# A change to a kernel

A Trainium2 kernel in Tile. Each change is traced through the code before it is run; then its result is given, and at the end why.

## The inputs

The reference program's inputs, by name, type and shape:

~~~text
L0_attn_x: float32 [4, 1024, 256]
L0_attn_w_qkv: float32 [768, 256]
L0_attn_w_proj: float32 [256, 256]
L0_attn_b_proj: float32 [256]
L0_attn_q_gamma: float32 [16]
L0_attn_q_beta: float32 [16]
L0_attn_k_gamma: float32 [16]
L0_attn_k_beta: float32 [16]
L0_ffn_w_gate: int32 [768, 256]
L0_ffn_w_up: int32 [768, 256]
L0_ffn_w_down: int32 [256, 768]
L1_attn_w_qkv: float32 [256, 768]
L1_attn_w_out: float32 [256, 256]
L1_attn_head_scales: float32 [8]
L1_ffn_norm_weight: float32 [256]
L1_ffn_router_weight: float32 [16, 256]
L1_ffn_router_bias: float32 [16]
L1_ffn_fc1_weight: float32 [12, 1024, 256]
L1_ffn_fc1_bias: float32 [12, 1024]
L1_ffn_fc2_weight: float32 [12, 256, 1024]
L1_ffn_fc2_bias: float32 [12, 256]
L1_ffn_constant_vectors: float32 [2, 256]
~~~

## The kernel

This version passes the check below. Parts that the changes do not touch are left out, as marked.

~~~python
from contextlib import ExitStack
import numpy as np
import concourse.bass as bass
import concourse.tile as tile
from concourse import mybir
from concourse._compat import with_exitstack
from concourse.masks import make_identity
F32 = mybir.dt.float32
BF16 = mybir.dt.bfloat16
I32 = mybir.dt.int32
AF = mybir.ActivationFunctionType
ALU = mybir.AluOpType
# ... lines 13 to 15 left out
P = 128
B, S, C = 4, 1024, 256
N = B * S
NT = N // P
TB = S // P
# ... lines 21 to 23 left out
FF1, E, EM, CAP = 1024, 16, 12, 512
ECH = CAP // P
NSLOT = EM * CAP
ROW = C + 4
NEG = -1.0e30
@with_exitstack
def postln_layers_kernel(ctx: ExitStack, tc: tile.TileContext, a: dict, out: bass.AP):
    nc = tc.nc
    const = ctx.enter_context(tc.tile_pool(name="const", bufs=1))
    dram = ctx.enter_context(tc.tile_pool(name="dram", bufs=1, space=DRAM))
    ident = const.tile([P, P], F32, name="ident")
    make_identity(nc, ident)
    mask_w = const.tile([P, 512], BF16, name="mask_w")
    nc.gpsimd.memset(mask_w, 0.0)
    nc.gpsimd.affine_select(
# ... lines 39 to 41 left out
        compare_op=ALU.is_ge,
        fill=NEG,
        base=0,
        channel_multiplier=1,
    )
    masked = const.tile([P, 512], BF16, name="masked")
    neg_half = const.tile([P, 1], F32, name="neg_half")
    nc.gpsimd.memset(neg_half, -0.5)
    ident_h = const.tile([P, P], BF16, name="ident_h")
    nc.vector.tensor_copy(ident_h, ident)
    ones_h = const.tile([P, P], BF16, name="ones_h")
    nc.gpsimd.memset(ones_h, 1.0)
    disp_d = dram.tile([NSLOT + 2 * N, ROW], F32, name="disp_d")
    acc_d = dram.tile([N + CAP, C], F32, name="acc_d")
    acc_rows = acc_d[0:N, :].rearrange("(p t) d -> p t d", t=NT)
    before = const.tile([P, P], F32, name="before")
    nc.gpsimd.memset(before, 1.0)
    nc.gpsimd.affine_select(
        out=before, in_=before, pattern=[[1, P]], compare_op=ALU.is_gt, fill=0.0, base=0, channel_multiplier=-1
    )
    ones = const.tile([P, P], F32, name="ones")
    nc.gpsimd.memset(ones, 1.0)
    eidx_i = const.tile([P, E], I32, name="eidx_i")
    nc.gpsimd.iota(eidx_i, pattern=[[1, E]], base=-E, channel_multiplier=0)
    eidx = const.tile([P, E], F32, name="eidx")
    nc.vector.tensor_copy(eidx, eidx_i)
    tok_i = const.tile([P, NT], I32, name="tok_i")
    nc.gpsimd.iota(tok_i, pattern=[[1, NT]], base=0, channel_multiplier=NT)
    none_f = const.tile([P, 2, NT], F32, name="none_f")
    for k in range(2):
        nc.vector.tensor_scalar_add(none_f[:, k], tok_i, float(NSLOT + k * N))
# ... lines 73 to 84 stand in the diff
        nc.gpsimd.tensor_scalar(rs, var, 1e-5, None, ALU.add)
        nc.gpsimd.tensor_tensor(rs, rs, neg_half.to_broadcast([P, n]), ALU.pow)
        return rs
    def normalise(x, mean, rs):
        nc.vector.tensor_scalar(x, x, mean, rs, ALU.subtract, ALU.mult)
    with ExitStack() as main:
        ps_s = main.enter_context(tc.tile_pool(name="ps_s", bufs=6, space=PSUM))
        ps_av = main.enter_context(tc.tile_pool(name="ps_av", bufs=1, space=PSUM))
        ps_m = main.enter_context(tc.tile_pool(name="ps_m", bufs=1, space=PSUM))
        wp = main.enter_context(tc.tile_pool(name="wp", bufs=1))
        act = main.enter_context(tc.tile_pool(name="act", bufs=1))
        only_first = ExitStack()
        fa = only_first.enter_context(tc.tile_pool(name="fa", bufs=1, side="right"))
        ordered = ExitStack()
# ... lines 99 to 101 left out
        def later(n, fn):
            due.append((now_at[0] + n, fn))
        def tick():
            now_at[0] += 1
            run = [f for at, f in due if at <= now_at[0]]
# ... lines 107 to 112 left out
        def bank(name, big):
            if big:
                return ps_s.tile([P, 512], F32, tag="s", name=name)
            return ps_m.tile([P, 512], F32, tag="m", name=name)
        def load_xin(b, j, name):
            t = fa.tile([P, 2, 256], F32, tag="xin", bufs=2, name=f"xin{name}_{b}_{j}")
            lo = b * S + j * 256
            nc.sync.dma_start(t, a["xT"][:, lo : lo + 256].rearrange("(c p) n -> p c n", p=P))
            return t
        w0 = fa.tile([P, 2, 3 * C], F32, name="w0")
# ... lines 123 to 133 left out
        cosT = fa.tile([P, TB, D0], F32, tag="tmp", bufs=1, name="cosT")
        nc.scalar.dma_start(cosT, a["cos"].rearrange("(t p) d -> p t d", p=P))
        sinT = act.tile([P, TB, D0], F32, tag="q1", bufs=G1, name="sinT")
# ... lines 137 to 142 left out
        wsum0 = act.tile([P, 2, 16], F32, tag="hT", bufs=1, name="wsum0")
        def centre(pr):
            w4 = w0[:, :, pr * 256 : (pr + 1) * 256].rearrange("p c (h d) -> p c h d", h=16)
            nc.vector.tensor_reduce(wsum0, w4, AX.X, ALU.add)
            nc.vector.tensor_scalar_mul(wsum0, wsum0, -1.0 / D0)
            nc.vector.tensor_tensor(w4, w4, wsum0.unsqueeze(3).to_broadcast([P, 2, 16, D0]), ALU.add)
# ... lines 149 to 151 left out
        gc, gs, bt = [], [], []
        for s in range(2):
            k = float(D0) ** -0.5 if s == 0 else 1.0
            c_, s_, b_ = [fa.tile([P, TB, D0], F32, name=f"rope_{n}_{s}") for n in ("gc", "gs", "bt")]
            x_ = fa.tile([P, TB, D0], F32, tag="tmpz", bufs=1, name=f"rope_x_{s}")
            for dst, vec, m in ((c_, gam, k * D0**0.5), (b_, bet, k)):
                nc.vector.tensor_tensor(dst, cosT, vec[:, s : s + 1, :].to_broadcast([P, TB, D0]), ALU.mult)
                nc.vector.tensor_scalar_mul(dst, dst, m)
            for dst, vec, m in ((s_, gam, k * D0**0.5), (x_, bet, k)):
                for to, of in swaps:
                    nc.vector.tensor_tensor(
                        dst[:, :, to], sinT[:, :, to], vec[:, s : s + 1, of].to_broadcast([P, TB, half]), ALU.mult
                    )
                nc.vector.tensor_scalar_mul(dst, dst, m)
            nc.vector.tensor_tensor(b_, b_, x_, ALU.add)
            gc.append(c_)
            gs.append(s_)
            bt.append(b_)
        tokq = []
        for i in range(2):
            tok = fa.tile([P, TB, 4, 32], F32, name=f"tokq_{i}")
            nc.gpsimd.memset(tok, 0.0)
            tokq.append(tok)
        tokk = fa.tile([P, TB, 4, 32], F32, name="tokk")
        nc.gpsimd.memset(tokk, 0.0)
        nc.gpsimd.memset(tokk[:, :, :, 16:17], 1.0)
        va0 = fa.tile([P, TB, H0, 32], F32, name="va0")
# ... lines 179 to 182 left out
        def project_qk(pr):
            b = 0
            xr = fa.tile([P, TB, 2, 8, D0], F32, tag="xr", bufs=1, name=f"xr_{b}_{pr}")
            ss = fa.tile([P, TB, 2, 8], F32, tag="ss", bufs=1, name=f"ss_{b}_{pr}")
            heads[b, pr] = (xr, ss)
            flat = ss.rearrange("p t s h -> p (t s h)")
            def roots(lo, hi):
                r = flat[:, lo:hi]
# ... lines 191 to 193 left out
            def piece(j, big):
                ps = bank(f"qk0_{b}_{pr}_{j}", big)
# ... lines 196 to 206 left out
                nc.scalar.copy(xr[:, 2 * j : 2 * j + 2].rearrange("p t s h d -> p (t s h d)"), ps)
                def sums():
                    nc.vector.tensor_reduce(
                        flat[:, j * 32 : (j + 1) * 32], sq.rearrange("p (h d) -> p h d", d=D0), AX.X, ALU.add
                    )
                if pr:
                    later(1, sums)
                    if j == 3:
                        later(2, lambda: roots(0, 128))
                else:
                    sums()
# ... lines 218 to 220 left out
        def project_v(b):
            def piece(j, big):
                xin = load_xin(b, j, "v") if b else xin0[j]
                ps = bank(f"v0_{b}_{j}", big)
# ... lines 225 to 233 left out
                nc.scalar.copy(va0[:, 2 * j : 2 * j + 2, :, 0:D0], ps.rearrange("p (t h d) -> p t h d", t=2, h=H0))
            return [lambda big, j=j: piece(j, big) for j in range(4)]
        qk_d, ss_d, v_d = {}, {}, {}
        for b in range(1, B):
            v_d[b] = dram.tile([P, TB * C], F32, name=f"v_d{b}")
            for pr in range(2):
                qk_d[b, pr] = dram.tile([P, TB * 256], F32, name=f"qk_d{b}{pr}")
                ss_d[b, pr] = dram.tile([P, TB * 16], F32, name=f"ss_d{b}{pr}")
# ... lines 242 to 246 left out
        def stash_qk(b, pr):
            kept = {}
            def piece(j, i, big):
                if (j, i) == (0, 0):
                    kept["x"] = act.tile([P, TB * 256], F32, tag="va1", bufs=1, name=f"xs_{b}_{pr}")
# ... lines 252 to 285 left out
        def load_heads(b, pr):
# ... lines 287 to 289 left out
            flat = ss.rearrange("p t s h -> p (t s h)")
# ... lines 291 to 307 left out
        class Maxima:
            def __init__(self, b, g, engines=None):
# ... lines 310 to 338 left out
                def steps():
# ... lines 340 to 350 left out
            def turn(self, s, u, big=False, name=""):
                pt = bank(f"pt{s}_{self.b}_{self.g}_{u}{name}", big)
                src = tokk if s else self.tok
# ... lines 354 to 373 left out
        class Attend:
# ... lines 375 to 405 left out
            def unload(self, qb, big=False):
                pt = bank(f"pto_{self.b}_{self.g}_{qb}", big)
# ... lines 408 to 420 left out
        xs = {}
        def load_x(b, t):
            x = act.tile([P, C], F32, tag="x", bufs=2 * TB, name=f"x_{b}_{t}")
            nc.sync.dma_start(x, a["x"][(b * TB + t) * P : (b * TB + t + 1) * P, :])
            xs[b, t] = x
            later(4, lambda x=x: nc.gpsimd.tensor_tensor(x, x, b0p, ALU.add))
        def wait(big):
            pass
        mvs, rrs, open_rows = {}, {}, set()
        def add_residual(b, t, ps, name):
            if t % 2 == 0:
                mvs[b] = act.tile([P, 2, 2], F32, tag="mv", bufs=4, name=f"mv_{name}_{b}_{t}")
            x, mv = xs[b, t], mvs[b]
            nc.vector.tensor_tensor(x, ps, x, ALU.add)
            st = act.tile([P, 6], F32, tag="bnst", bufs=4, name=f"st_{name}_{b}_{t}")
            nc.vector.bn_stats(st, x)
            nc.vector.bn_aggr(mv[:, t % 2], st)
            if t % 2:
                key = (b, t // 2)
                def root():
                    rs = inv_std(act, mv[:, :, 1], 2, f"{name}_{b}_{t}")
                    if name == "a1":
                        if t == 1:
                            rrs[b] = act.tile([P, TB], F32, tag="rr", bufs=2, name=f"rr_{b}")
                        rr = rrs[b][:, t - 1 : t + 1]
                        nc.gpsimd.tensor_tensor(rr, rs, rs, ALU.mult)
                        nc.gpsimd.tensor_tensor(rr, rr, mv[:, :, 1], ALU.mult)
                        inv_std(act, rr, 2, f"rms_{b}_{t}", rr)
                    def rows():
                        for i in range(2):
                            normalise(xs[b, t - 1 + i], mv[:, i, 0:1], rs[:, i : i + 1])
                        open_rows.discard(key)
                    later(1, rows)
                open_rows.add(key)
                later(1, root)
        def project_out(b, j, oT, w, name, big):
            ps = bank(f"pp{name}_{b}_{j}", big)
# ... lines 458 to 464 left out
        def out_project0(b):
            oTs = {}
            def turn(h, c, big):
                if c == 0:
                    oTs[h] = act.tile([P, 2, 512], F32, tag="hT", bufs=1, name=f"oTa0_{b}_{h}")
                pt = bank(f"pta0_{b}_{h}_{c}", big)
                for i in range(4):
                    nc.tensor.transpose(
                        pt[:, i * P : (i + 1) * P], oq0[b][:, 4 * h + i, c * P : (c + 1) * P], ident
                    )
                nc.scalar.copy(oTs[h][:, c, :], pt)
# ... lines 476 to 490 left out
        def turn_x(b, j, name, big):
            assert (b, j) not in open_rows
            d = act.tile([P, 2, 256], F32, tag="xT", bufs=2, name=f"xT{name}_{b}_{j}")
            pt = bank(f"ptx{name}_{b}_{j}", big)
            for c in range(2):
                for i in range(2):
                    o = (2 * c + i) * P
                    nc.tensor.transpose(pt[:, o : o + P], xs[b, 2 * j + i][:, c * P : (c + 1) * P], ident)
            nc.scalar.copy(d.rearrange("p c n -> p (c n)"), pt)
            return d
        def ffn0(b):
            xT, hT = {}, {}
            def turn(j, big):
                xT[j] = turn_x(b, j, "f", big)
            def gate_up(j, f, big):
                if f == 0:
                    hT[j] = act.tile([P, FF0 // P, 256], F32, tag="hT", bufs=1, name=f"hT_{b}_{j}")
                ps = bank(f"gu_{b}_{j}_{f}", big)
                for i, w in enumerate((wg, wu)):
# ... lines 510 to 519 left out
                nc.vector.scalar_tensor_tensor(sg, sg, 1.0, ps[:, 0:256], ALU.add, ALU.mult)
                nc.vector.tensor_tensor(hT[j][:, f, :], ps[:, 256:512], sg, ALU.mult)
            def down(j, i, big):
                dn = bank(f"dn_{b}_{j}_{i}", big)
                for f in range(FF0 // P):
                    nc.tensor.matmul(
                        dn[:, :C],
                        hT[j][:, f, i * P : (i + 1) * P],
# ... lines 528 to 531 left out
                add_residual(b, 2 * j + i, dn[:, :C], "f")
            out = [lambda big: turn(0, big)]
            for j in range(4):
                out += [lambda big, j=j, f=f: gate_up(j, f, big) for f in range(FF0 // P)]
                if j < 3:
                    out.append(lambda big, j=j: turn(j + 1, big))
# ... lines 538 to 540 left out
        def late_tile(b, shape, dt, tag, bufs, name):
            if b < B - 2:
                return act.tile(shape, dt, tag=tag, bufs=1, name=name)
            return tail.tile(shape, dt, tag=tag, bufs=bufs, name=name)
        def route(b):
# ... lines 546 to 548 left out
            def logits(j, big):
                if j == 0:
                    lgs[b] = act.tile([P, TB, E], F32, tag="lg", bufs=1, name=f"lg_{b}")
                pl = bank(f"pl_{b}_{j}", big)
                for i in range(2):
                    for c in range(2):
                        nc.tensor.matmul(
                            pl[:, i * E : (i + 1) * E],
# ... lines 557 to 561 left out
                routed.add((b, j))
                for i in range(2):
                    t = 2 * j + i
                    nc.vector.scalar_tensor_tensor(
                        lgs[b][:, t, :], pl[:, i * E : (i + 1) * E], rrs[b][:, t : t + 1], rb, ALU.mult, ALU.add
                    )
            tu, lo = [[lambda big, j=j, f=f: f(j, big) for j in range(4)] for f in (turn, logits)]
            return tu, lo
        def dispatch(b, big, part=None):
            n = TB if part is None else TB // 2
            first = 0 if part is None else part * n
            name = f"{b}" if part is None else f"{b}{'ab'[part]}"
            v = {}
            def small(key, w=n, dt=F32):
                v[key] = act.tile([P, w], dt, tag=f"v_{key}", bufs=1, name=f"{key}_{name}")
                return v[key]
            def over_e(t):
                return t.unsqueeze(2).to_broadcast([P, n, E])
            def logits():
                return lgs[b][:, first : first + n, :]
            eidx_b = eidx.unsqueeze(1).to_broadcast([P, n, E])
            rows = slice(b * TB + first, b * TB + first + n)
            def choose(k):
                assert (b, (first + n) // 2 - 1) in routed
                lg = logits()
                if k == 0:
# ... lines 588 to 594 stand in the diff
                nc.vector.tensor_tensor(o, lg, over_e(g), ALU.is_equal)
                nc.vector.tensor_tensor(o, o, eidx_b, ALU.mult)
                nc.vector.tensor_reduce(i, o, AX.X, ALU.min)
                nc.vector.tensor_tensor(o, eidx_b, over_e(i), ALU.is_equal)
                if k == 0:
                    nc.vector.scalar_tensor_tensor(lg, o, NEG, lg, ALU.mult, ALU.add)
                else:
                    nc.vector.tensor_tensor(v["w"][:, 1], g, v["g"][:, 0], ALU.subtract)
                    nc.vector.memset(v["w"][:, 0], 1.0)
                    nc.scalar.activation(v["w"][:, 1], v["w"][:, 1], AF.Exp)
            def queue():
                both, cum = v["both"], v["cum"]
                nc.vector.tensor_tensor(both, v["oh", 0], v["oh", 1], ALU.add)
# ... lines 608 to 651 stand in the diff
                    v["cv"] = fa.tile([P, 2, C], F32, tag="xin", bufs=2, name=f"cv_{name}")
                else:
# ... lines 654 to 665 stand in the diff
                    ins = nc.gpsimd.indirect_dma_start(
                        out=disp_d,
                        out_offset=bass.IndirectOffsetOnAxis(ap=v["si"][:, k, t : t + 1], axis=0),
                        in_=v["st", t // 2][:, t % 2, :],
                        in_offset=None,
                    )
# ... lines 672 to 700 stand in the diff
            def turn(j, big):
                if j == 0:
                    for g in range(G1):
                        qTs[b, g] = act.tile([P, S], F32, tag="q1", bufs=G1, name=f"qT1_{b}_{g}")
                        kTs[b, g] = act.tile([P, S], F32, tag="k1", bufs=G1, name=f"kT1_{b}_{g}")
                    va1[b] = act.tile([P, TB, C], F32, tag="va1", bufs=1, name=f"va1_{b}")
                xT[j] = turn_x(b, j, "a", big)
            def piece(j, s, big):
                ps = bank(f"p1_{b}_{j}_{s}", big)
                for i in range(2):
                    for c in range(2):
                        if s == 2:
                            lhs, rhs = xT[j][:, c, i * P : (i + 1) * P], w1v[:, c, :]
                        else:
                            lhs, rhs = (w1qf, w1k)[s][:, c, i * P : (i + 1) * P], xT[j][:, c, :]
                        nc.tensor.matmul(ps[:, i * 256 : (i + 1) * 256], lhs, rhs, start=c == 0, stop=c == 1)
                if s == 2:
                    nc.scalar.copy(va1[b][:, 2 * j : 2 * j + 2, :].rearrange("p t c -> p (t c)"), ps)
                else:
                    for g in range(G1):
                        to = (qTs, kTs)[s][b, g][:, j * 256 : (j + 1) * 256]
                        nc.scalar.copy(to, ps[:, g * 256 : (g + 1) * 256])
            out = []
            for j in range(4):
                out.append(lambda big, j=j: turn(j, big))
# ... lines 726 to 728 left out
        class Maxima1:
            def __init__(self, b, g):
                self.b, self.g = b, g
                self.part = act.tile([P, TB, 2, 4], F32, tag="part", bufs=3, name=f"part1_{b}_{g}")
                self.nmT = act.tile([P, S], BF16, tag="nmT", bufs=2, name=f"nmT_{b}_{g}")
            def unit(self, t, u):
# ... lines 735 to 747 left out
                for h in range(4):
                    part = self.part[:, t, u, h : h + 1]
                    if diag:
                        nc.vector.tensor_tensor_reduce(
                            masked[:, :n], scs[h][:, :n], mask_w[:, 512 - n :], -1.0, -NEG, ALU.add, ALU.min, part
# ... lines 753 to 755 left out
            def split(self, u):
# ... lines 757 to 760 left out
                for k in range(3):
                    nc.vector.tensor_copy(nm3[:, :, :, k], m)
                    if k < 2:
                        nc.vector.tensor_tensor(m, m, nm3[:, :, :, k], ALU.subtract)
            def turn(self, u):
                pt = ps_s.tile([P, S], BF16, tag="s", name=f"ptm_{self.b}_{self.g}_{u}")
                for i in range(4):
                    nc.tensor.transpose(
                        pt[:, i * P : (i + 1) * P], nm3[:, i].rearrange("p h d -> p (h d)"), ident_h
                    )
                nc.vector.tensor_copy(self.nmT[:, u * 512 : (u + 1) * 512], pt[:, :512])
        class Attend1:
            def __init__(self, m, oT):
                self.m, self.oT, self.b, self.g, self.pes = m, oT, m.b, m.g, {}
            def scores(self, i):
# ... lines 776 to 791 left out
                for hp in range(2):
# ... lines 793 to 795 left out
                    if kt >= 4 * qb:
                        d = pe[:, :, off : off + P]
                        nc.gpsimd.affine_select(
# ... lines 799 to 801 left out
                            compare_op=ALU.is_ge,
                            fill=0.0,
                            base=0,
                            channel_multiplier=-1,
                        )
                    pes.append(pe)
                self.pes[i] = pes
            def values(self, i):
# ... lines 810 to 816 left out
                for k, av in enumerate(self.av):
                    for h in range(4):
                        o = 32 * (4 * self.g + h)
                        nc.tensor.matmul(
                            av[32 * h : 32 * h + 32, off:],
                            ones[:, :32] if k else va1[self.b][:, kt, o : o + 32],
# ... lines 823 to 826 left out
                if kt == 4 * qb + 3:
# ... lines 828 to 831 left out
                    nc.scalar.copy(rc, self.av[1])
                    nc.scalar.copy(vs, self.av[0])
                    def divide(k):
# ... lines 835 to 837 left out
                        nc.gpsimd.tensor_tensor(to, vs[:, q], rc[:, q], ALU.mult)
# ... lines 839 to 841 left out
        oq0, oT1, ends = {}, {}, {}
        def first_units(b):
            oq0[b] = act.tile([P, TB, C], F32, tag="oq", bufs=2, name=f"oq0_{b}")
            last = None
            for g in range(G0):
                n = 4 * b + g
                at = Attend(groups[n], oq0[b])
                mx = groups.get(n + 1)
                for i in range(16):
                    for hp in range(2):
                        then = []
                        for j in range(2):
                            if mx is not None:
                                then += [at.head(i, 2 * hp + j), mx.head(i, 2 * (1 - hp) + j)]
                            elif hp == 0:
                                then += [at.head(i, 2 * j), at.head(i, 2 * j + 1)]
                        for fn in then:
                            fn()
                        if hp == 0:
                            if i > 0:
                                at.values(i - 1)
# ... lines 863 to 889 left out
        def second_units(b):
            oT1[b] = act.tile([P, G1, S], F32, tag="oq", bufs=2, name=f"oT1_{b}")
            mx = [Maxima1(b, g) for g in range(G1)]
            at = [Attend1(m, oT1[b]) for m in mx]
# ... lines 894 to 924 left out
        def weave(units, n, pieces, big, mid=(), at=0, side=(), side_at=0, rate=1):
            mid, side = list(mid), list(side)
            done, total = 0, len(pieces) + len(mid)
            for u, _ in enumerate(units):
# ... lines 929 to 932 left out
                if u >= at and mid:
# ... lines 934 to 943 left out
            for step in side:
                step()
                tick()
        def straight(pieces):
            for k, piece in enumerate(pieces):
# ... lines 949 to 963 left out
        b0p = wp.tile([P, C], F32, name="b0p")
        nc.sync.dma_start(b0p, a["b0p"].partition_broadcast(P))
        w0p = wp.tile([P, 2, C], F32, name="w0p")
        nc.sync.dma_start(w0p, a["w0p"].rearrange("(c p) f -> p c f", p=P))
        def dequant(src, name, n, scale):
            w = wp.tile([P, n, 2 * FF0 // n], F32, name=name)
            parts = []
            def load():
                wi = act.tile([P, n, 2 * FF0 // n], I32, tag="hT", bufs=1, name=f"{name}_i")
                nc.sync.dma_start(wi, a[src].rearrange("(c p) f -> p c f", p=P))
                parts.append(wi.rearrange("p c f -> p (c f)"))
# ... lines 975 to 983 left out
        w1k = wp.tile([P, 2, C], F32, name="w1k")
        nc.sync.dma_start(w1k, a["w1k"].rearrange("(c p) f -> p c f", p=P))
        w1v = wp.tile([P, 2, C], F32, name="w1v")
        nc.sync.dma_start(w1v, a["w1v"].rearrange("(c p) f -> p c f", p=P))
        w1o = wp.tile([P, 2, C], F32, name="w1o")
# ... lines 989 to 996 left out
        def geometric(c):
            if c == 0:
                nc.vector.tensor_tensor(dhs, dirs, hsc.unsqueeze(2).to_broadcast([P, H1, 3]), ALU.mult)
            nc.vector.tensor_tensor(wdir, w1q[:, c, :, 0:3], dirs, ALU.mult)
            nc.vector.tensor_reduce(wsum, wdir, AX.X, ALU.add)
            nc.vector.tensor_tensor(wdir, dhs, wsum.unsqueeze(2).to_broadcast([P, H1, 3]), ALU.mult)
            nc.vector.tensor_scalar_mul(w1q[:, c], w1q[:, c], float(D1) ** -0.5)
            nc.vector.tensor_tensor(w1q[:, c, :, 0:3], w1q[:, c, :, 0:3], wdir, ALU.add)
        wr = wp.tile([P, 2, E], F32, name="wr")
        nc.sync.dma_start(wr, a["wr"].rearrange("(c p) e -> p c e", p=P))
        rb = wp.tile([P, E], F32, name="rb")
# ... lines 1008 to 1010 left out
        nw = wp.tile([P, C], F32, name="nw")
        nc.sync.dma_start(nw, a["nw"].partition_broadcast(P))
        def router():
            nc.vector.tensor_tensor(wr, wr, nwc.unsqueeze(2).to_broadcast([P, 2, E]), ALU.mult)
        empty = {}
        def empty_slots(e):
            if e < 0:
                empty["z"] = z = act.tile([P, ECH, ROW], F32, tag="hT", bufs=1, name="empty")
                nc.gpsimd.memset(z, 0.0)
                none = act.tile([P, ECH], I32, tag="v_none", bufs=1, name="none")
                nc.gpsimd.iota(none, pattern=[[P, ECH]], base=N, channel_multiplier=1)
                nc.gpsimd.tensor_copy(z[:, :, ROW - 1].bitcast(I32), none)
            elif e < EM:
                to = disp_d[e * CAP : (e + 1) * CAP, :].rearrange("(c p) d -> p c d", p=P)
                nc.scalar.dma_start(to, empty["z"])
            else:
                rest = acc_d[N : N + CAP, :].rearrange("(c p) d -> p c d", p=P)
                based.append(nc.sync.dma_start(rest, empty["z"][:, :, 0:C]).ins)
        stash = []
        for b in range(1, B):
# ... lines 1031 to 1033 left out
        for k, i in enumerate((0, 2, 4, 6, 1, 3, 5, 7, *range(8, 16))):
# ... lines 1035 to 1053 left out
        prep = [lambda t=t: load_x(0, t) for t in range(TB)] + [lambda: geometric(0), lambda: geometric(1), router]
        prep += [lambda: empty_slots(-1)] + [lambda: None] * 3 + [lambda e=e: empty_slots(e) for e in range(EM + 1)]
        wg, steps = dequant("wg", "wg", 2, 1.0 / 127.0)
        prep += steps
        wu, steps = dequant("wu", "wu", 2, 0.5 / 127.0)
        prep += steps
        wd, steps = dequant("wd", "wd", 6, 1.0 / 127.0)
        prep += steps
        def first_end(b):
            return [lambda big: ends[b](big)] + out_project0(b)
        def second_end(b):
            tu, lo = route(b)
            out = [wait] * 3 + out_project1(b) + [wait, tu[0], wait]
            return out + [lo[0], tu[1], wait, lo[1], tu[2], wait, lo[2], tu[3], wait, lo[3]]
# ... lines 1068 to 1073 left out
        for t in range(TB):
            load_x(1, t)
        weave(first_units(1), 64, project_v(1) + first_end(0) + ffn0(0) + project1(0), False, [lambda big: load_heads(2, 0)], 30)
        for b in (1, 2):
            ffn = ffn0(b)
            ends_b = first_end(b)
            weave(
                second_units(b - 1),
                29,
                ends_b[:1] + load_v(b + 1) + [lambda big, b=b: load_heads(b + 1, 1)] + ends_b[1:] + ffn[:cut],
                True,
            )
            weave(
                first_units(b + 1),
                64,
                second_end(b - 1) + ffn[cut:] + project1(b),
                False,
# ... lines 1091 to 1097 stand in the diff
        tail = ctx.enter_context(tc.tile_pool(name="tail", bufs=1, side="right"))
        def load_expert(e, engine):
            f1 = mw.tile([P, 2, FF1], F32, tag="f1", bufs=2, name=f"f1_{e}")
            nc.sync.dma_start(f1, a["fc1"][e].rearrange("(c p) f -> p c f", p=P))
            f2 = mw.tile([P, FF1 // P, C], F32, tag="f2", bufs=2, name=f"f2_{e}")
            engine.dma_start(f2, a["fc2"][e].rearrange("(c p) f -> p c f", p=P))
            return f1, f2
        loaded = [load_expert(e, nc.sync) for e in range(2)]
        cvs = tail.tile([P, 2, C], F32, name="cvs")
        nc.sync.dma_start(cvs.rearrange("p k c -> p (k c)"), a["cv"].partition_broadcast(P))
        b1 = mw.tile([P, EM, FF1 // P], F32, name="b1")
        nc.sync.dma_start(b1.rearrange("p e f -> p (e f)"), a["b1"])
        b2 = mw.tile([P, EM, C], F32, name="b2")
        nc.sync.dma_start(b2.rearrange("p e c -> p (e c)"), a["b2"].partition_broadcast(P))
        weave(second_units(2), 29, first_end(3) + ffn0(3), True)
# ... lines 1113 to 1120 stand in the diff
            [proj[10], proj[11]],
            [proj[12], tu2[0]],
            [proj[13], proj[14]],
            [proj[15], lo2[0]],
            [tu2[1]],
            [lo2[1]],
            [tu2[2]],
            [lo2[2]],
            [tu2[3]],
# ... lines 1130 to 1148 stand in the diff
                fn()
        for _ in range(3):
            tick()
        out3[2](True)
        tick()
        out3[3](True)
        tick()
        tu[2](True)
        tick()
        lo[2](True)
# ... lines 1159 to 1205 stand in the diff
                for c in range(2):
                    nc.tensor.matmul(
                        ph[:, i * CAP : (i + 1) * CAP],
                        f1[:, c, (f + i) * P : (f + i + 1) * P],
                        dmT[:, c, :],
                        start=c == 0,
                        stop=c == 1,
                    )
            for i in range(2):
                nc.scalar.activation(
                    hT[:, f + i, :], ph[:, i * CAP : (i + 1) * CAP], AF.Gelu, bias=b1[:, e, f + i : f + i + 1]
                )
        yo = mo.tile([P, ECH, C], F32, tag="yo", bufs=2, name=f"yo_{e}")
        added.append([])
        for c in range(ECH):
            py = ps_av.tile([P, 512], F32, tag="av", name=f"py_{e}_{c}")
            for f in range(FF1 // P):
                nc.tensor.matmul(py[:, :C], hT[:, f, c * P : (c + 1) * P], f2[:, f, :], start=f == 0, stop=f == FF1 // P - 1)
            nc.vector.tensor_tensor(yo[:, c, :], py[:, :C], b2[:, e, :], ALU.add)
            nc.vector.tensor_scalar_mul(yo[:, c, :], yo[:, c, :], w[:, c : c + 1])
            ins = nc.gpsimd.indirect_dma_start(
                out=acc_d,
                out_offset=bass.IndirectOffsetOnAxis(ap=dm[:, c, C + 3 : C + 4].bitcast(I32), axis=0),
                in_=yo[:, c, :],
                in_offset=None,
                compute_op=ALU.add,
            )
            for other in added[e + 1]:
                tc.declare_no_dep(ins.ins, other, reason="different rows")
            for other in added[e] if e else based:
                tc.add_manual_dep(ins.ins, other.name, must, reason="the same rows")
            added[e + 1].append(ins.ins)
        if e + 2 < EM:
            loaded.append(load_expert(e + 2, nc.scalar))
    GRP = 4
    xo = []
    for t0 in range(0, NT, GRP):
        x = mo.tile([P, GRP, C], F32, tag="xo", bufs=NT // GRP, name=f"xo_{t0}")
        ins = nc.sync.dma_start(x, acc_rows[:, t0 : t0 + GRP, :])
        for other in added[EM]:
            tc.add_manual_dep(ins.ins, other.name, must, reason="all experts' rows")
        xo.append(x)
    done = []
    def finish(x, mv, rs, sh, t0):
        last = t0 + GRP == NT
        for t in range(GRP):
# ... lines 1252 to 1255 left out
            if t % 2 and last:
                lo = t0 + t - 1
                eng = nc.sync if t == 1 else nc.scalar
                eng.dma_start(out[lo * P : (lo + 2) * P, :].rearrange("(t p) d -> p t d", p=P), x[:, t - 1 : t + 1])
        if not last:
            nc.sync.dma_start(out[t0 * P : (t0 + GRP) * P, :].rearrange("(t p) d -> p t d", p=P), x)
    for k, x in enumerate(xo):
        t0 = k * GRP
        mv = mo.tile([P, GRP, 2], F32, tag="mvo", bufs=4, name=f"mvo_{t0}")
        for t in range(GRP):
            st = mo.tile([P, 6], F32, tag="bnst", bufs=4, name=f"st_o_{t0 + t}")
            nc.vector.bn_stats(st, x[:, t])
            nc.vector.bn_aggr(mv[:, t], st)
        rs = inv_std(mo, mv[:, :, 1], GRP, f"o_{t0}")
        sh = mo.tile([P, GRP], F32, tag="sho", bufs=4, name=f"sho_{t0}")
        nc.gpsimd.tensor_scalar(sh, mv[:, :, 0], -1.0, None, ALU.mult)
        nc.gpsimd.tensor_tensor(sh, sh, rs, ALU.mult)
        done.append((x, mv, rs, sh, t0))
# ... lines 1274 to 1276 left out
def _arrays(i):
    f = np.float32
    x = np.asarray(i["L0_attn_x"]).reshape(N, C)
# ... lines 1280 to 1287 left out
    w0 = np.concatenate([w0[:, k : k + C // 2] for k in (0, C, C // 2, C + C // 2)] + [w0[:, 2 * C :]], 1)
    arrays = {
# ... lines 1290 to 1301 left out
        "w1q": w1[:, :C],
        "w1k": w1[:, C : 2 * C],
        "w1v": w1[:, 2 * C :],
# ... lines 1305 to 1307 left out
        "nw": np.asarray(i["L1_ffn_norm_weight"]),
# ... lines 1309 to 1312 left out
        "b1": np.asarray(i["L1_ffn_fc1_bias"]).reshape(EM, FF1 // P, P).transpose(2, 0, 1).reshape(P, -1),
        "fc2": np.asarray(i["L1_ffn_fc2_weight"]).transpose(0, 2, 1),
        "b2": np.asarray(i["L1_ffn_fc2_bias"]).reshape(-1),
        "cv": np.asarray(i["L1_ffn_constant_vectors"]).reshape(-1),
    }
    return {k: np.ascontiguousarray(v) for k, v in arrays.items()}
def kernel(**inputs):
# ... lines 1320 to 1327 left out
    out = nc.dram_tensor("out_0", (N, C), F32, kind="ExternalOutput").ap()
# ... lines 1329 to 1331 left out
    return r.results[0]["out_0"].reshape(B, S, C)
~~~

## The check

Each version is built for the chip and then run in the instruction-level simulator with its race detector on. The run must end, and the outputs must be finite and agree with the reference within bounds. A version can fail by a data race, a semaphore race, a deadlock, NaN or inf, wrong values, a read of memory that it has not written, or a refusal by the build. The simulator fills memory that was never written with NaN and refuses most reads of bytes that still belong to an earlier tile. Tile gives a tile its slot at its first write; tiles of one tag take their slots in the order in which the code first writes them, while other ready work may be reordered; a deadlock over slots is found when the kernel is built.

## Change 1, to the kernel above

~~~diff
--- before.py
+++ after.py
@@ -73,12 +73,13 @@
     count = const.tile([P, E], F32, name="count")
     nc.gpsimd.memset(count, 0.0)
     spacer = const.tile([P, 1], F32, name="spacer")
-    def transpose_to(dst, src, pool, name):
+    spacer2 = const.tile([P, 1], F32, name="spacer2")
+    def transpose_to(dst, src, pool, name, copy):
         n = dst.shape[1]
         pt = pool.tile([P, 512], F32, tag="m", name=name)
         for i in range(n):
             nc.tensor.transpose(pt[:, i * P : (i + 1) * P], src(i), ident)
-        nc.any.tensor_copy(dst, pt[:, : n * P].rearrange("p (n q) -> p n q", n=n))
+        copy(dst, pt[:, : n * P].rearrange("p (n q) -> p n q", n=n))
     def inv_std(work, var, n, name, rs=None):
         if rs is None:
             rs = work.tile([P, n], F32, tag="rstd", bufs=4, name=f"rs_{name}")
@@ -588,7 +589,7 @@
                     t = late_tile(b, [P, 2, ROW], F32, "xn", 12, f"oh_{name}").rearrange("p i d -> p (i d)")
                     for i, key in enumerate((("oh", 0), ("oh", 1), "both", "cum")):
                         v[key] = t[:, i * n * E : (i + 1) * n * E].rearrange("p (t e) -> p t e", t=n)
-                    for key in ("g", "ei", "pk", "keep", "w", "step"):
+                    for key in ("g", "ei", "pk", "keep", "w", "step", "at"):
                         v[key] = act.tile([P, 2, n], F32, tag=f"v_{key}", bufs=1, name=f"{key}_{name}")
                 g, i, o = v["g"][:, k], v["ei"][:, k], v["oh", k]
                 nc.vector.tensor_reduce(g, lg, AX.X, ALU.max)
@@ -608,44 +609,48 @@
                 nc.vector.tensor_copy(cum[:, 0], count)
                 for t in range(n):
                     nc.vector.tensor_tensor(cum[:, t + 1] if t + 1 < n else count, cum[:, t], both[:, t], ALU.add)
+            def prepare():
+                ei, none = v["ei"], none_f[:, :, rows]
+                nc.vector.tensor_scalar(v["step"], ei, -float(EM), None, ALU.is_ge)
+                nc.vector.tensor_scalar(v["at"], ei, float(CAP), float(NSLOT), ALU.mult, ALU.add)
+                nc.vector.tensor_tensor(v["at"], v["at"], none, ALU.subtract)
+                v["meta"] = meta = act.tile([P, n, 4], F32, tag="v_meta", bufs=1, name=f"meta_{name}")
+                nc.vector.tensor_copy(meta[:, :, 0], ei[:, 0])
+                nc.vector.tensor_copy(meta[:, :, 3].bitcast(I32), tok_i[:, rows])
             def positions():
-                flat = v["both"].rearrange("p t e -> p (t e)")
-                pos = bank(f"pos_{name}", big)[:, : n * E]
-                nc.tensor.matmul(pos, before, flat, start=True, stop=False)
+                v["pos"] = pos = bank(f"pos_{name}", big)[:, : n * E]
+                nc.tensor.matmul(pos, before, v["both"].rearrange("p t e -> p (t e)"), start=True, stop=False)
                 nc.tensor.matmul(pos, ones, v["cum"].rearrange("p t e -> p (t e)"), start=False, stop=True)
-                nc.vector.tensor_copy(flat, pos)
+            def places():
+                nc.vector.tensor_copy(v["both"].rearrange("p t e -> p (t e)"), v["pos"])
             def slots():
-                pk, keep, w, ei, step = [v[key] for key in ("pk", "keep", "w", "ei", "step")]
+                pk, keep, w = v["pk"], v["keep"], v["w"]
+                none = none_f[:, :, rows]
                 for k, scr in enumerate((logits(), v["cum"])):
                     nc.vector.tensor_tensor(scr, v["both"], v["oh", k], ALU.mult)
                     nc.vector.tensor_reduce(pk[:, k], scr, AX.X, ALU.add)
-                none = none_f[:, :, rows]
                 nc.vector.tensor_scalar(keep, pk, float(CAP), None, ALU.is_lt)
                 nc.vector.tensor_tensor(w, w, keep, ALU.mult)
-                nc.vector.tensor_scalar(step, ei, -float(EM), None, ALU.is_ge)
-                nc.vector.tensor_tensor(keep, keep, step, ALU.mult)
-                nc.vector.scalar_tensor_tensor(pk, ei, float(CAP), pk, ALU.mult, ALU.add)
-                nc.vector.scalar_tensor_tensor(pk, pk, float(NSLOT), none, ALU.add, ALU.subtract)
+                nc.vector.tensor_tensor(keep, keep, v["step"], ALU.mult)
+                nc.vector.tensor_tensor(pk, pk, v["at"], ALU.add)
                 nc.vector.tensor_tensor(pk, pk, keep, ALU.mult)
                 v["si"] = si = act.tile([P, 2, n], I32, tag="v_si", bufs=2, name=f"si_{name}")
                 nc.vector.tensor_tensor(si, pk, none, ALU.add)
             def weights():
-                gs, gz, w = small("gs"), small("gz"), v["w"]
+                gs, gz, w, meta = small("gs"), small("gz"), v["w"], v["meta"]
                 nc.vector.tensor_tensor(gs, w[:, 0], w[:, 1], ALU.add)
                 nc.vector.tensor_scalar(gz, gs, 0.0, None, ALU.is_le)
                 nc.vector.tensor_tensor(gs, gs, gz, ALU.add)
                 nc.vector.reciprocal(gs, gs)
                 nc.vector.tensor_tensor(w, w, gs.unsqueeze(1).to_broadcast([P, 2, n]), ALU.mult)
-                v["meta"] = meta = act.tile([P, n, 4], F32, tag="v_meta", bufs=1, name=f"meta_{name}")
-                nc.vector.tensor_copy(meta[:, :, 0], v["ei"][:, 0])
                 nc.vector.tensor_tensor(meta[:, :, 1], w[:, 0], w[:, 1], ALU.subtract)
                 nc.vector.tensor_copy(meta[:, :, 2], w[:, 1])
-                nc.vector.tensor_copy(meta[:, :, 3].bitcast(I32), tok_i[:, rows])
+            def shares():
                 v["we"] = we = act.tile([P, n, 3], F32, tag="v_we", bufs=3, name=f"we_{name}")
                 wo = v["oh", 1][:, :, 1:4]
                 for k, t in enumerate((we, wo)):
                     nc.vector.tensor_tensor(
-                        t, v["oh", k][:, :, 1:4], w[:, k].unsqueeze(2).to_broadcast([P, n, 3]), ALU.mult
+                        t, v["oh", k][:, :, 1:4], v["w"][:, k].unsqueeze(2).to_broadcast([P, n, 3]), ALU.mult
                     )
                 nc.vector.tensor_tensor(we, we, wo, ALU.add)
                 if b < B - 2:
@@ -654,12 +659,17 @@
                     v["cv"] = cvs
                     return
                 nc.sync.dma_start(v["cv"].rearrange("p k c -> p (k c)"), a["cv"].partition_broadcast(P))
-            def stage(i):
-                v["st", i] = st = late_tile(b, [P, 2, ROW], F32, "xn", 12, f"row_{name}_{i}")
-                nc.vector.tensor_copy(st[:, :, C:ROW], v["meta"][:, 2 * i : 2 * i + 2, :])
-                for t in (2 * i, 2 * i + 1):
-                    r, u = st[:, t % 2, :], first + t
-                    nc.vector.scalar_tensor_tensor(r[:, 0:C], xs[b, u], rrs[b][:, u : u + 1], nw, ALU.mult, ALU.mult)
+            def staged(i):
+                if ("st", i) not in v:
+                    v["st", i] = late_tile(b, [P, 2, ROW], F32, "xn", 12, f"row_{name}_{i}")
+                return v["st", i]
+            def row(t):
+                u = first + t
+                nc.vector.scalar_tensor_tensor(
+                    staged(t // 2)[:, t % 2, 0:C], xs[b, u], rrs[b][:, u : u + 1], nw, ALU.mult, ALU.mult
+                )
+            def ends(i):
+                nc.vector.tensor_copy(staged(i)[:, :, C:ROW], v["meta"][:, 2 * i : 2 * i + 2, :])
             def send(t):
                 for k in range(2):
                     nc.gpsimd.memset(spacer, 0.0)
@@ -672,29 +682,40 @@
                     for other in sent:
                         tc.declare_no_dep(ins.ins, other, reason="different rows")
                     sent.append(ins.ins)
-            def base(t):
+            def base(t, k):
                 x, u = xs[b, first + t], first + t
-                nc.vector.scalar_tensor_tensor(
-                    x, v["st", t // 2][:, t % 2, 0:C], v["we"][:, t, 0:1], x, ALU.mult, ALU.add
+                vec = v["cv"][:, k - 1] if k else v["st", t // 2][:, t % 2, 0:C]
+                nc.vector.scalar_tensor_tensor(x, vec, v["we"][:, t, k : k + 1], x, ALU.mult, ALU.add)
+                if k == 2:
+                    based.append(nc.sync.dma_start(acc_rows[:, b * TB + u, :], x).ins)
+                    if b + 2 < B:
+                        load_x(b + 2, u)
+            def at_once(*fns):
+                return lambda: [fn() for fn in fns]
+            sends = [lambda t=t: send(t) for t in range(n)]
+            bases = [[lambda t=t, k=k: base(t, k) for k in range(3)] for t in range(n)]
+            rows_ = [lambda t=t: row(t) for t in range(n)]
+            ends_ = [lambda i=i: ends(i) for i in range(n // 2)]
+            out = [lambda: choose(0), lambda: choose(1)]
+            if b < B - 2:
+                out += [at_once(queue, prepare), at_once(positions, places), slots, at_once(weights, shares)]
+                for t in range(n):
+                    out.append(rows_[t] if t % 2 else at_once(ends_[t // 2], rows_[t]))
+                    out += [at_once(sends[t], bases[t][0]), *bases[t][1:]]
+                return out
+            steps = out + [queue, positions, prepare, places, slots, weights]
+            return steps, rows_, ends_, sends, [shares] + [fn for fns in bases for fn in fns]
+        sent, based = [], []
+        must = mybir.DependencyInfo(mybir.DependencyClass.Sync, mybir.DependencyReason.DATA)
+        def load_rows(e, dm):
+            n = ECH if e else 1
+            for c in range(0, ECH, n):
+                lo = e * CAP + c * P
+                ins = nc.sync.dma_start(
+                    dm[:, c : c + n], disp_d[lo : lo + n * P, :].rearrange("(c p) d -> p c d", p=P)
                 )
-                for k in range(2):
-                    nc.vector.scalar_tensor_tensor(
-                        x, v["cv"][:, k], v["we"][:, t, 1 + k : 2 + k], x, ALU.mult, ALU.add
-                    )
-                based.append(nc.sync.dma_start(acc_rows[:, b * TB + u, :], x).ins)
-                if b + 2 < B:
-                    load_x(b + 2, u)
-            def both_steps(t):
-                send(t)
-                base(t)
-            out = [lambda: choose(0), lambda: choose(1), queue, positions, slots, weights]
-            if b < B - 2:
-                for i in range(n // 2):
-                    out += [lambda i=i: stage(i), lambda i=i: both_steps(2 * i), lambda i=i: both_steps(2 * i + 1)]
-                return out
-            out += [lambda i=i: stage(i) for i in range(n // 2)] + [lambda t=t: send(t) for t in range(n)]
-            return out, [lambda t=t: base(t) for t in range(n)]
-        sent, based = [], []
+                for other in sent:
+                    tc.add_manual_dep(ins.ins, other.name, must, reason="rows of all tokens")
         qTs, kTs, va1 = {}, {}, {}
         def project1(b):
             xT = {}
@@ -1091,7 +1112,7 @@
                 [lambda big, b=b: load_heads(b + 2, 0)] if b + 2 < B else (),
                 30,
                 dispatch(b - 1, False),
-                30,
+                26,
             )
         only_first.close()
         mw = ctx.enter_context(tc.tile_pool(name="mw", bufs=1, side="right"))
@@ -1113,8 +1134,8 @@
         out2, (tu2, lo2) = out_project1(2), route(2)
         proj, out3, (tu, lo) = project1(3), out_project1(3), route(3)
         straight(proj[:4] + out2[:1] + proj[4:8] + out2[1:2])
-        steps2, sums2 = dispatch(2, True)
-        steps3, sums3 = dispatch(3, True, 0)
+        steps2, rows2, ends2, sends2, sums2 = dispatch(2, True)
+        steps3, rows3, ends3, sends3, sums3 = dispatch(3, True, 0)
         plan = [
             [out2[2], proj[8]],
             [out2[3], proj[9]],
@@ -1130,19 +1151,27 @@
             [lo2[3]],
         ]
         plan = [[lambda p=p: p(True) for p in ps] for ps in plan] + [[] for _ in range(17)]
-        for u, step in enumerate(steps2[:5]):
-            plan[12 + u].append(step)
-        plan[17] += steps2[5:8]
-        plan[18] += steps2[8:10]
-        for u, step in enumerate(steps2[10:]):
+        plan[12] += steps2[:1]
+        plan[13] += steps2[1:2]
+        plan[14] += steps2[2:3] + steps2[4:5]
+        plan[15] += steps2[3:4] + steps2[5:6] + rows2[:1]
+        plan[16] += steps2[6:7] + rows2[1:3]
+        plan[17] += steps2[7:8] + ends2 + sums2[:1] + rows2[3:4]
+        plan[18] += rows2[4:6]
+        plan[19] += rows2[6:8]
+        for u, step in enumerate(sends2):
             plan[18 + u].append(step)
-        for u, p in ((16, out3[0]), (17, out3[1]), (18, tu[0]), (19, lo[0]), (19, tu[1]), (20, lo[1])):
+        for u, step in enumerate(sums2[1:]):
+            plan[20 + u // 3].append(step)
+        for u, p in ((16, out3[0]), (17, out3[1]), (19, tu[0]), (20, lo[0]), (20, tu[1]), (21, lo[1])):
             plan[u].append(lambda p=p: p(True))
-        for u, step in enumerate(steps3[:5]):
-            plan[21 + u].append(step)
-        plan[26] += steps3[5:8]
-        for u in range(2):
-            plan[27 + u].append(steps3[8 + u])
+        plan[22] += steps3[:1]
+        plan[23] += steps3[1:2]
+        plan[24] += steps3[2:3] + steps3[4:5]
+        plan[25] += steps3[3:4] + steps3[5:6] + rows3[:1]
+        plan[26] += steps3[6:7] + rows3[1:3]
+        plan[27] += steps3[7:8] + ends3 + sums3[:1] + rows3[3:]
+        plan[28] += sends3[:1]
         for u, _ in enumerate(second_units(3)):
             tick()
             for fn in plan[u]:
@@ -1159,47 +1188,40 @@
         tu[3](True)
         lo[3](True)
         assert not due
-        more, sums = dispatch(3, True, 1)
-        for step in steps3[10:] + more:
+        steps, rows, ends_, sends, sums = dispatch(3, True, 1)
+        for step in sends3[1:] + steps[:5] + rows[:1] + steps[5:] + ends_ + rows[1:] + sends:
+            step()
+        nc.scalar.activation(spacer2, ones[:, 0:1], AF.Gelu)
+        dm0 = tail.tile([P, ECH, ROW], F32, name="dm0")
+        load_rows(0, dm0)
+        for step in sums3[1:] + sums:
             step()
         ordered.close()
-        for step in sums2 + sums3 + sums:
-            step()
     ps_big = ctx.enter_context(tc.tile_pool(name="ps_ph", bufs=2, space=PSUM))
     ps_av = ctx.enter_context(tc.tile_pool(name="ps_py", bufs=2, space=PSUM))
     ps_m = ctx.enter_context(tc.tile_pool(name="ps_pt", bufs=2, space=PSUM))
     mo = ctx.enter_context(tc.tile_pool(name="mo", bufs=1))
-    must = mybir.DependencyInfo(mybir.DependencyClass.Sync, mybir.DependencyReason.DATA)
-    def load_rows(e):
-        dm = mo.tile([P, ECH, ROW], F32, tag="dm", bufs=2, name=f"dm_{e}")
-        n = ECH if e else 1
-        for c in range(0, ECH, n):
-            lo = e * CAP + c * P
-            ins = nc.sync.dma_start(
-                dm[:, c : c + n], disp_d[lo : lo + n * P, :].rearrange("(c p) d -> p c d", p=P)
-            )
-            for other in sent:
-                tc.add_manual_dep(ins.ins, other.name, must, reason="rows of all tokens")
-        return dm
     added = [[]]
-    rows = [load_rows(0)]
+    rows = [dm0]
     for e in range(EM):
         f1, f2 = loaded[e]
         dm = rows[e]
+        dmT = mo.tile([P, 2, CAP], F32, tag="dmT", bufs=2, name=f"dmT_{e}")
+        hT = mo.tile([P, FF1 // P, CAP], F32, tag="hTm", bufs=2, name=f"hTm_{e}")
         if e + 1 < EM:
-            rows.append(load_rows(e + 1))
+            rows.append(mo.tile([P, ECH, ROW], F32, tag="dm", bufs=2, name=f"dm_{e + 1}"))
+            load_rows(e + 1, rows[-1])
         w = mo.tile([P, ECH], F32, tag="w", bufs=2, name=f"w_{e}")
         nc.vector.scalar_tensor_tensor(w, dm[:, :, C], float(e - EM), dm[:, :, C + 1], ALU.is_equal, ALU.mult)
         nc.vector.tensor_tensor(w, w, dm[:, :, C + 2], ALU.add)
-        dmT = mo.tile([P, 2, CAP], F32, tag="dmT", bufs=2, name=f"dmT_{e}")
         for c in range(2):
             transpose_to(
                 dmT[:, c, :].rearrange("p (n q) -> p n q", n=ECH),
                 lambda i: dm[:, i, c * P : (c + 1) * P],
                 ps_m,
                 f"ptd_{e}_{c}",
+                nc.any.tensor_copy if e else nc.scalar.copy,
             )
-        hT = mo.tile([P, FF1 // P, CAP], F32, tag="hTm", bufs=2, name=f"hTm_{e}")
         for f in range(0, FF1 // P, 2):
             ph = ps_big.tile([P, S], F32, tag="big", name=f"ph_{e}_{f}")
             for i in range(2):
~~~

### Trace

1. The hunks in order.
- `spacer2` is a new [P, 1] F32 const tile, and `transpose_to` takes a `copy` argument.
- `choose` gains key `"at"`, which means tag `v_at`, bufs=1, [P, 2, n].
- `prepare` takes over `step`, `at` and two columns of `meta`. `positions` splits into matmuls and `places`, and `weights` into itself and `shares`.
- `stage` becomes `staged`, `row` and `ends`, on tag `xn`. `base` is cut by `k`, and the step lists are rebuilt. `load_rows` and `must` move earlier.
- `side_at` goes from 30 to 26, and the `plan` indices are rewritten.
- At the end, `dm0` is a new tile in `tail`, its load and a Gelu on `spacer2` come before the sums, and `ordered.close()` moves after the sums.
- Expert loop: `dm0` replaces `dm_0`, and two `mo.tile` calls move up.

2. Const tile and Gelu. `nc.scalar.activation(spacer2, ones[:, 0:1], AF.Gelu)` reads `ones`, filled by `nc.gpsimd.memset(ones, 1.0)`. It writes SBUF F32, and nothing reads `spacer2`. The Trainium skill ("ScalarE: Activation LUTs") says that a table load is placed before every activation needing one, so a later function does not meet a wrong table. Closed.

3. `transpose_to`. The printed call passes five arguments: for e=0 `nc.scalar.copy`, a PSUM read and an SBUF F32 write on ScalarE, which is legal. Whether an omitted line holds another caller is not shown.

4. Slot arithmetic. Before: `pk = (ei*512 + pk) + 6144 - none`. Now `at = ei*512 + 6144 - none`, and `pk + at` follows. With `eidx` at base -16, ei runs from -16 to -1, and `ei*512` from -8192 to -512. `none` is 6144 plus up to 2·4096. All are integers below 2^24, so fp32 is exact. `keep` multiplies by `v["step"]`, the same comparison as before. `none_f[:, :, rows]` uses `rows`, still the slice in `dispatch`; the new list is `rows_`. Equal values.

5. Is `meta` whole before it is copied? `prepare` writes columns 0 and 3, `weights` writes 1 and 2, and `ends` reads all four. Steps are 0 choose, 1 choose, 2 queue, 3 positions, 4 prepare, 5 places, 6 slots, 7 weights. For b=2: plan[14] has queue and prepare; 15 positions, places, row 0; 16 slots, rows 1 and 2; 17 weights, then `ends2`, then shares. All columns are written before `ends2`. For the last part, `steps[5:] + ends_` gives the same order. For b<2, `at_once(weights, shares)` precedes the first `ends_[0]`. Closed.

6. PSUM of `pos`. The reader is now a separate step; can the bank be reused between? In plan[15] `steps2[3:4] + steps2[5:6]` are adjacent. In the last part only `prepare` and row 0 lie between, and neither asks for a bank. With `big` False they run in one `at_once`. The tile stays live until `places` reads it. The start/stop flags are unchanged: the first matmul covers the columns with start=True. Closed.

7. Tag `xn` for b<2: bufs=1, shared by `oh_` and every `row_`. The last users of `oh_` are `shares` (`we`, `wo`), before `ends_[0]` writes `row_0`. Then t=0: ends, row, send+base0, base1, base2; t=1: row, send+base0. At t=2 `ends_[1]` first writes the next tile, and every reader of the old one (send 0, send 1, the k=0 bases) precedes it. Bases k=1 and k=2 read `cv`, not `st`. At t=6 the pattern repeats. No cycle.

8. Tag `xn` in `tail`, bufs=12. b=2 takes 1+4 tiles, and each half of b=3 takes 1+2: total 11, so nothing is reused. `oh_` needs 4·8·16 = 512 floats of 520.

9. Are rows complete before a send? b=2: rows end at 4:6 in plan[18] and 6:8 in plan[19]; send t stands at 18+t. Send 0 follows `ends2` (17) and row 0 (15); send 4 at 22 follows row 4 at 18; send 7 at 25 follows row 7 at 19. First half of b=3: rows end in plan[27], and `sends3[0]` is at 28. The last half sends after `rows[1:]`. No unwritten bytes.

10. `row` needs the unmodified x, which `base` overwrites. For b=2, bases sit at 20 + u//3, from 20 to 27, all rows by 19. `base` k=0 reads `v["st"]` and `v["we"]`; `shares` is at 17 and also sets `v["cv"]`. For b=3, `sums3[1:] + sums` follow all rows, and `sums[0]` is that half's `shares`. For b<2 each row stands before its own bases. Closed.

11. Other reused tags. `v_w` and `v_ei` for b=3 are taken at plan[22]; the last reader for b=2 is `shares` at 17. `v_meta` is retaken at 24, after `ends2` at 17; the last half retakes it after `ends3` at 27. `v_si` has two slots: the last half takes b=2's, whose sends end at 25. `v_we` has three slots and needs three. `lg`: `lo[0]` at 20 follows slots for b=2 at 16. `choose` for b=3 at 22 follows `lo[1]` at 21, satisfying its assert. `plan` has 12+17 = 29 entries, index 28 included.

12. `side_at` 26. The b<2 list has 6 + 8·4 = 38 steps, and 26+38 = 64, the `n` passed to `weave`. Could the assert on `routed` fail by starting four units sooner? `second_end` needs 3 waits, 4 projections if one per pair of tiles, and 13 more, about 20 pieces. The piece rate depends on `cut`, and the body of `weave` is left out. With about 54 pieces over 64 units, unit 26 has had about 21. Open, but likely to hold.

13. DRAM order. `load_rows(0, dm0)` runs after `sends`, so `sent` is full when `add_manual_dep` loops over it. `must` and `sent` are defined before. The first expert's accumulating DMA depends on every member of `based`, all appended before the expert loop. The Trainium skill ("DMA: Bandwidth & Descriptors") orders DMAs only through a completion semaphore; `DependencyClass.Sync` asks for it. The sync queue now holds dm0 loads ahead of the base stores; no send waits for such a store, so no circle.

14. Expert loop. `dm0` is in `tail`, opened on `ctx`, so it outlives `main`. `dm_1` to `dm_11` rotate two slots: `dm_3`, loaded in trip 2, waits for trip 1's readers of `dm_1`, which are earlier code. `dmT` and `hTm` get slots at first write, so moving the calls changes nothing.

15. Space. `dm0` adds 4·260·4 = 4160 bytes per partition, `v_at` 64 bytes and `spacer2` 4 before padding, while `act` is still open. The full total cannot be formed, because tiles of `act` are in omitted lines.

16. Weighing. No fault is established. The riskiest new access is the early read of `disp_d` into `dm0`, closed by `for other in sent:` with `must` after all sends. What remains open is space in `tail`, the `routed` assert at 26 and whether an omitted line holds another caller of `transpose_to` (step 3). The forecast is a pass.

Verdict before the run: it passes the check (chance of passing: 80 in 100).

### Result

The version passed the check. It also gave the right result on a Trainium2 chip.

## Why change 1 passed

A near version deadlocked:

~~~text
DeadlockException: Deadlock detected!
Tile gu_1_2_4_9115 (needed by I-9116, InstMatmult from kernel.py::512) is waiting for a slot of tag 'm' of pool 'ps_m' (bufs=1); all of that tag's slots are held by pos_0_9112.
If the tiles on a line above must be live at the same time, raise bufs= for their tag or give some of them another tag.
  line 1350, in kernel: with tile.TileContext(nc) as tc:
~~~

From that version to this one (the hunks that bear on the fault; 3 others are left out):

~~~diff
--- before.py
+++ after.py
@@ -622,8 +622,9 @@
                 nc.tensor.matmul(pos, before, v["both"].rearrange("p t e -> p (t e)"), start=True, stop=False)
                 nc.tensor.matmul(pos, ones, v["cum"].rearrange("p t e -> p (t e)"), start=False, stop=True)
+            def places():
+                nc.vector.tensor_copy(v["both"].rearrange("p t e -> p (t e)"), v["pos"])
             def slots():
                 pk, keep, w = v["pk"], v["keep"], v["w"]
                 none = none_f[:, :, rows]
-                nc.vector.tensor_copy(v["both"].rearrange("p t e -> p (t e)"), v["pos"])
                 for k, scr in enumerate((logits(), v["cum"])):
                     nc.vector.tensor_tensor(scr, v["both"], v["oh", k], ALU.mult)
@@ -698,10 +699,10 @@
             out = [lambda: choose(0), lambda: choose(1)]
             if b < B - 2:
-                out += [at_once(queue, prepare), positions, slots, at_once(weights, shares)]
+                out += [at_once(queue, prepare), at_once(positions, places), slots, at_once(weights, shares)]
                 for t in range(n):
                     out.append(rows_[t] if t % 2 else at_once(ends_[t // 2], rows_[t]))
                     out += [at_once(sends[t], bases[t][0]), *bases[t][1:]]
                 return out
-            steps = out + [at_once(queue, positions), prepare, slots, weights]
+            steps = out + [queue, positions, prepare, places, slots, weights]
             return steps, rows_, ends_, sends, [shares] + [fn for fns in bases for fn in fns]
         sent, based = [], []
~~~

The fragile place is the PSUM tile `pos` in `dispatch(b - 1, False)`. With `big` False, `bank` takes it from `ps_m`, tag `m`, which has `bufs=1`. `weave` runs those side steps among pieces that are also built with `big` False, and `gate_up` asks `bank` for the same slot.

In the near version `positions` and `slots` were separate steps, and the `tensor_copy` that reads `v["pos"]` stood in `slots`. The message shows the result: `gu_1_2_4_9115` needs the slot while `pos_0_9112` holds it. In code order the read that would free `pos` comes after that piece. The message names waiter and holder, not the rest of the cycle; that the copy is held behind the waiting piece is likely.

The passing version puts the copy into `places` and runs `at_once(positions, places)`, so no piece can be written between the matmuls and the read. The kernel before the change had the same protection: its `positions` ended with `nc.vector.tensor_copy(flat, pos)`. Batches 2 and 3 use `big` True, tag `s` with `bufs=6`, so there `places` may stand apart.

The deciding rule, that with `bufs=1` a tag's slot must be released before its next tile's first write, comes from the message and the check's text. The near version built no program. The passing version also ran correctly on a chip.

The trace in hindsight. The forecast was right. Step 6 decided it, with "With `big` False they run in one `at_once`"; it did not name `bufs=1` of `ps_m` or the `gate_up` pieces that compete for that slot.

Step 11 is false in three points. The first two are in one sentence: "`v_w` and `v_ei` for b=3 are taken at plan[22]; the last reader for b=2 is `shares` at 17". `shares` does not read `v["ei"]`; its last reader is `prepare`, in plan[14]. `v_w` is first written in `choose(1)`, so its slot for b=3 is taken at plan[23]. Step 11 also says that `v_we` "needs three" slots: in code order the last bases of `sums2` stand in plan[27] before `sums3[:1]`, and `sums[0]` follows `sums3[1:]`, so each `we` is last read before the next is written.

The pass settles the `routed` assert of step 12 and the space of step 15. Step 12 rested on a guess at `cut` and the omitted body of `weave`; step 15 and the other-caller doubt of step 3 rested on left-out lines, and the build closes the latter too.

To carry over. When a step that fills a PSUM tile is split from the step that reads it, check the `bufs` of its tag and whether interleaved pieces first write a tile of that tag between the two.
